# A change to a kernel

A Trainium2 kernel in raw Bass. Each change is traced through the code before it is run; then its result is given, and at the end why.

## The inputs

The reference program's inputs, by name, type and shape:

~~~text
L0_attn_x: float32 [1, 2048, 128]
L0_attn_norm_in_w: float32 [128]
L0_attn_conv_w: float32 [128, 1, 4]
L0_attn_conv_b: float32 [128]
L0_attn_Wq: float32 [128, 512]
L0_attn_Wk: float32 [128, 512]
L0_attn_Wv: float32 [128, 512]
L0_attn_Wo: float32 [512, 128]
L0_attn_Wspike: float32 [128, 512]
L0_attn_Wau: float32 [128, 64]
L0_attn_bau: float32 [64]
L0_attn_Wad: float32 [64, 512]
L0_attn_bad: float32 [512]
L0_attn_alpha_spike: float32 [1, 8, 64]
L0_attn_Wbeta: float32 [128, 8]
L0_attn_bbeta: float32 [8]
L0_attn_beta_spike: float32 [1, 8, 64]
L0_attn_head_norm_w: float32 [8, 64]
L0_attn_Wu1: float32 [128, 64]
L0_attn_bu1: float32 [64]
L0_attn_Wu2: float32 [64, 128]
L0_attn_bu2: float32 [128]
L0_attn_ff_norm_w: float32 [128]
L0_attn_Wff1: float32 [128, 512]
L0_attn_Wff3: float32 [128, 512]
L0_attn_Wff2: float32 [512, 128]
L0_ffn_w1: float32 [128, 512]
L0_ffn_b1: float32 [512]
L0_ffn_w2: float32 [512, 128]
L0_ffn_b2: float32 [128]
L0_c: float32 [1, 128]
L0_wmod: float32 [128, 768]
L1_attn_wq: float32 [128, 128]
L1_attn_wk: float32 [128, 128]
L1_attn_wv: float32 [128, 128]
L1_attn_wo: float32 [128, 128]
L1_ffn_ln_gamma: float32 [128]
L1_ffn_ln_beta: float32 [128]
L1_ffn_fc1_q: int32 [128, 512]
L1_ffn_fc1_scales: float32 [1, 512]
L1_ffn_fc1_bias: float32 [512]
L1_ffn_fc2_q: int32 [512, 128]
L1_ffn_fc2_scales: float32 [4, 128]
L1_ffn_fc2_bias: float32 [128]
L1_c: float32 [1, 128]
L1_wmod: float32 [128, 768]
~~~

## The kernel

This version passes the check below. Parts that the changes do not touch are left out, as marked.

~~~python
from contextlib import ExitStack
import concourse.bass as bass
from concourse import mybir
F32 = mybir.dt.float32
I32 = mybir.dt.int32
U8 = mybir.dt.uint8
ALU = mybir.AluOpType
ACT = mybir.ActivationFunctionType
AX = mybir.AxisListType.X
P = 128
T, D = 2048, 128
NT = T // P
# ... lines 13 to 16 left out
NF = FF // P
# ... lines 18 to 22 left out
BASE = 8
# ... lines 24 to 34 left out
    def at(self, name, i=0):
        return i * len(self.names) + self.index[name] + self.credit
    def before(self, name, i):
        return self.at(name, i) - len(self.names)
    def one(self, name):
        assert self.names[self.done % len(self.names)] == name, (name, self.done)
        self.done += 1
        return 1
def bc(ap, shape):
    return ap.to_broadcast(shape)
def setup_phase(nc, m, a):
    with ExitStack() as ctx:
        setup_tensors(nc, ctx, m)
        a.x, a.mods, a.weights = sources(m, a.ins)
        def steps(names):
            return Steps(names.split())
# ... lines 51 to 53 left out
        pool_done = ctx.enter_context(nc.semaphore("setup_pool_done"))
# ... lines 55 to 57 left out
        vector_done = ctx.enter_context(nc.semaphore("setup_vector_done"))
        vec = steps("""
            eps c0 sum mean center var_sum norm c1 c2 c3
            ones_c g_neg g_max g_sign g_sign2 g_fin rows_c1 cols_c1
            h1 h hvar rms_in conv_w tap0 tap1 tap2 tap3 floor s1 s2 silu
            spike_beta masks first_neg flags states""" + " drive1 drive3 drive5 drive7 drive9 drive11 drive13 drive15")
# ... lines 64 to 81 left out
        def _(eng):
# ... lines 83 to 91 left out
            own = m.maskf[:, 0:P].rearrange("p (b s) -> p b s", s=BASE)
# ... lines 93 to 198 left out
            eng.tensor_reduce(st[:, 16:32], x[:, :, :], AX, ALU.add).then_inc(vector_done, vec.one("sum"))
# ... lines 200 to 273 left out
def spike_phase(nc, m):
    SURE = 3
    with ExitStack() as ctx:
# ... lines 277 to 282 left out
        def _(eng):
            def a_pass():
# ... lines 285 to 300 left out
                eng.tensor_reduce(m.flag[:, 0:1], m.wide_t[:, 0:32], AX, ALU.max).then_inc(step, 1)
# ... lines 302 to 313 left out
def delta_phase(nc, m):
    with ExitStack() as ctx:
# ... lines 316 to 334 left out
        pe, act, vec = (Steps(names[e + "_back"].split(), 1) for e in ("tensor", "scalar", "vector"))
# ... lines 336 to 370 left out
        def _(eng):
            eng.sem_inc(pool_front, fpool.credit)
            def front(n):
# ... lines 374 to 377 left out
                eng.tensor_tensor(m.push[:, :, :], m.spk[:, :, :], bc(m.aspike[:, :].unsqueeze(2), [P, NP, P]), ALU.mult).then_inc(pool_front, fpool.one("push"))
# ... lines 379 to 392 left out
        def _(eng):
# ... lines 394 to 396 left out
            def front_tokens(n):
                eng.wait_ge(tensor_front, fpe.before("v", n))
                eng.activation(m.hh_tile[:, :], m.hh[:, tok(n)], ACT.Copy).then_inc(scalar_front, fact.one("hh"))
            def front_kq(n):
# ... lines 401 to 403 left out
                eng.activation(kq[:, 0, :], m.ps[:, 4, :], ACT.Copy).then_inc(scalar_front, fact.one("k"))
                eng.wait_ge(tensor_front, fpe.at("q", n))
                eng.activation(kq[:, 1, :], m.ps[:, 5, :], ACT.Copy).then_inc(scalar_front, fact.one("q"))
# ... lines 407 to 437 left out
            def front_late(n):
                eng.wait_ge(vector_back, vec.before("keep", n))
                eng.activation(m.last[:, :].unsqueeze(2), g3[:, :, P - 1:P], ACT.Exp).then_inc(scalar_front, fact.one("last"))
                eng.wait_ge(tensor_front, fpe.at("v", n))
                eng.wait_ge(vector_back, vec.before("rest", n))
                eng.activation(m.v[:, :], m.ps[:, 3, :], ACT.Copy).then_inc(scalar_front, fact.one("v"))
            def transposed(i):
                for n, x in enumerate(HALVES):
                    eng.wait_ge(tensor_back, pe.at(f"tr{x}", i))
                    eng.activation(m.tm[:, 4 * n:4 * n + 4, :], m.ps[:, 4 + n, :].rearrange("p (h t) -> p h t", t=P), ACT.Copy).then_inc(scalar_back, act.one(f"tr{x}"))
            def join(i, s):
                for n, x in enumerate(HALVES):
                    hs = slice(4 * n, 4 * n + 4)
                    eng.wait_ge(tensor_back, pe.at(f"X{s}{x}", i))
                    src = m.ps[:, 4 + n, 0:256].rearrange("p (h b s) -> p h b s", h=4, s=s)
                    dst = head_halves(m.xf, s, hs, 0)
                    if HD // s == 1:
                        src, dst = src[:, :, 0, :], dst[:, :, 0, :]
                    eng.activation(dst, src, ACT.Copy).then_inc(scalar_back, act.one(f"X{s}{x}"))
            def state(i):
                eng.wait_ge(tensor_back, pe.at("kend", i))
                eng.activation(m.k_end_rows[:, :], m.ps[:, 4, :], ACT.Copy).then_inc(scalar_back, act.one("kend"))
                eng.wait_ge(tensor_back, pe.at("solved", i))
                eng.activation(m.u_rows[:, :], m.ps[:, 5, :], ACT.Copy).then_inc(scalar_back, act.one("solved"))
# ... lines 462 to 464 left out
                eng.activation(y[:, :, :, HD:P], m.ps[:, 7, 0:256].rearrange("p (c v) -> p c v", c=NP).unsqueeze(2), ACT.Copy).then_inc(scalar_back, act.one("out"))
# ... lines 466 to 497 left out
            for s in LEVELS[1:]:
                join(NT - 1, s)
            state(NT - 1)
        @block.tensor
        def _(eng):
            eng.sem_inc(tensor_front, fpe.credit)
            eng.sem_inc(tensor_back, pe.credit)
            def head(h):
                return slice(HD * (h % 2), HD * (h % 2) + HD), slice(P * (h // 2), P * (h // 2) + P)
            def project(bank, w, rhs, rows=P):
# ... lines 508 to 535 left out
            def blocks(i, ahead):
# ... lines 537 to 545 left out
                for s in UPPER:
# ... lines 547 to 555 left out
                    for n, x in enumerate(HALVES):
# ... lines 557 to 560 left out
                        for h in range(n, H, 2):
                            ks, cs = head(h)
                            half = slice(HD * (h // 2), HD * (h // 2) + HD)
# ... lines 564 to 566 left out
                for n, x in enumerate(HALVES):
                    for h in range(4 * n, 4 * n + 4):
                        ins = eng.transpose(m.ps[:, 4 + n, P * (h % 4):P * (h % 4) + P], m.tt[:, h, :], m.ident[:, :])
                    ins.then_inc(tensor_back, pe.one(f"tr{x}"))
            def join(i, s):
                def cols(t, which):
                    return t.rearrange("p (b two s) -> p b two s", two=2, s=s)[:, :, which, :]
                for n, x in enumerate(HALVES):
                    if s == 2:
                        eng.wait_ge(scalar_back, act.at(f"tr{x}", i))
                        eng.wait_ge(vector_back, vec.at("up64b", i))
                    else:
                        eng.wait_ge(vector_back, vec.at(f"TX{x}{s // 2}", i))
                    for h in range(4 * n, 4 * n + 4):
                        ins = eng.matmul(m.ps[:, 4 + n, HD * (h % 4):HD * (h % 4) + HD], bt[s][:, h, :], cols(m.tm[:, h, :], 0), start=True, stop=True)
                    ins.then_inc(tensor_back, pe.one(f"X{s}{x}"))
                for n, x in enumerate(HALVES):
                    eng.wait_ge(scalar_back, act.at(f"X{s}{x}", i))
                    if s > 2:
                        eng.wait_ge(vector_back, vec.at(f"XT{x}{s // 2}", i))
                    if s < 64:
                        for h in range(4 * n, 4 * n + 4):
                            eng.matmul(m.ps[:, 6 + n, HD * (h % 4):HD * (h % 4) + HD], m.tt[:, h, :], cols(m.xf[:, h, :], 0), start=True, stop=True)
                    for h in range(4 * n, 4 * n + 4):
                        ins = eng.matmul(m.ps[:, 6 + n, 256 + HD * (h % 4):256 + HD * (h % 4) + HD], m.xf[:, h, :], cols(m.tt[:, h, :], 1), start=True, stop=True)
                    ins.then_inc(tensor_back, pe.one(f"XT{x}{s}"))
            def state1(i):
# ... lines 594 to 598 left out
                for c in range(NP):
                    ins = eng.transpose(m.ps[:, 4, c * P:c * P + P], m.k_end[:, c * P:c * P + P], m.ident[:, :])
# ... lines 601 to 623 left out
            with eng.Fori(0, NT - 1) as i:
# ... lines 625 to 627 left out
                join(i, 2)
                front_sums(i + 1)
                join(i, 4)
                front_count(i + 1)
                join(i, 8)
                join(i, 16)
                join(i, 32)
                eng.wait_ge(vector_front, fvec.at("active", i + 1))
                join(i, 64)
# ... lines 637 to 641 left out
            for s in LEVELS[1:]:
                join(NT - 1, s)
# ... lines 644 to 647 left out
        def _(eng):
# ... lines 649 to 655 left out
            def front_spikes(n):
# ... lines 657 to 659 left out
                eng.tensor_scalar(m.spk[:, :, :].unsqueeze(2), u, 1.0, None, ALU.is_gt).then_inc(vector_front, fvec.one("spikes"))
                eng.wait_ge(tensor_front, fpe.at("au", n))
                eng.tensor_scalar(m.au_x[:, :], m.ps[0:R, 6, 0:P], m.bau[:, 0:1], FLOOR, ALU.add, ALU.max).then_inc(vector_front, fvec.one("au0"))
            def front_au(n):
                eng.wait_ge(scalar_front, fact.at("au_e", n))
                eng.tensor_scalar(m.au_e[:, :], m.au_e[:, :], 1.0, None, ALU.add).then_inc(vector_front, fvec.one("au1"))
# ... lines 666 to 677 left out
            def front_z(n):
                eng.wait_ge(tensor_front, fpe.at("drive_a", n))
                eng.wait_ge(pool_front, fpool.at("push", n))
                eng.tensor_tensor(zb[:, 0, :], m.ps[:, 0, :], m.push[:, :, :].rearrange("p c t -> p (c t)"), ALU.add).then_inc(vector_front, fvec.one("z"))
                eng.wait_ge(vector_front, fvec.at("z", n))
                eng.tensor_scalar(zb[:, 0, :], zb[:, 0, :], MIN_LOG_GATE, None, ALU.max).then_inc(vector_front, fvec.one("zfloor"))
            def front_exponents(n):
# ... lines 685 to 689 left out
                eng.tensor_tensor_scan(gf, m.scan_keep[:, :, :].rearrange("p c t -> p (c t)"), zb[:, 0, :], 0.0, ALU.mult, ALU.add).then_inc(vector_front, fvec.one("G"))
                eng.wait_ge(vector_front, fvec.at("G", n))
                gb = gf.rearrange("p (b s) -> p b s", s=BASE)
                eng.tensor_tensor(mid.rearrange("p (b s) -> p b s", s=BASE), gb, bc(gb[:, :, BASE // 2 - 1:BASE // 2], [P, 512 // BASE, BASE]), ALU.subtract).then_inc(vector_front, fvec.one("mid"))
            def front_exponents2(n):
                eng.wait_ge(tensor_back, pe.before("up64b", n))
                for s in UPPER:
                    gs, xs = halves(gf, s), halves(up_lift[s], s)
                    split = bc(gs[:, :, 0, s - 1:s], [P, 256 // s, s])
                    eng.tensor_tensor(xs[:, :, 0, :], split, gs[:, :, 0, :], ALU.subtract).then_inc(vector_front, fvec.one(f"lo{s}"))
                    eng.tensor_tensor(xs[:, :, 1, :], gs[:, :, 1, :], split, ALU.subtract).then_inc(vector_front, fvec.one(f"hi{s}"))
                eng.tensor_tensor(end_lift.rearrange("p (c t) -> p c t", t=P), bc(g3[:, :, P - 1:P], [P, NP, P]), g3, ALU.subtract).then_inc(vector_front, fvec.one("toend"))
            def front_unit(n):
# ... lines 703 to 711 left out
                eng.tensor_tensor(m.kq_base[:, :, :], kq[:, :, :], bc(base_p.unsqueeze(1), [P, 2, 512]), ALU.mult).then_inc(vector_front, fvec.one("kq_base"))
# ... lines 713 to 718 left out
            def front_late(n):
# ... lines 720 to 722 left out
                eng.tensor_tensor(m.kq_all[:, :, :], kq[:, :, :], bc(all_lift.unsqueeze(1), [P, 2, 512]), ALU.mult).then_inc(vector_front, fvec.one("kq_all"))
                eng.tensor_tensor(m.k_end[:, :], m.beta_k[:, :], end_lift, ALU.mult).then_inc(vector_front, fvec.one("k_end"))
            def blocks(i):
                for n in range(4):
# ... lines 727 to 729 left out
                    hs = slice(4 * (n // 2) + n % 2, 4 * (n // 2) + 4, 2)
# ... lines 731 to 733 left out
                    eng.copy_predicated(m.a_qk[:, hs, :], bc(m.mask[:, 0:P].unsqueeze(1), [P, 2, P]), ps[:, :, 1, :]).then_inc(vector_back, vec.one(f"base{n}"))
                for s in UPPER:
                    at = BANK_OF[s]
                    for n, x in enumerate(HALVES):
                        eng.wait_ge(tensor_back, pe.at(f"up{s}{x}", i))
                        ps = m.ps[:, at + n, :].rearrange("p (h a b s) -> p h a b s", h=4, a=2, s=s)
                        hs = slice(n, H, 2)
# ... lines 741 to 744 left out
                        if s == 64:
                            q = slice(0, HD)
# ... lines 747 to 752 left out
                    if s == 8:
                        eng.scalar_tensor_tensor(m.tt[:, :, :], bt[1][:, :, :], -1.0, bc(m.ident[:, :].unsqueeze(1), [P, H, P]), ALU.mult, ALU.add).then_inc(vector_back, vec.one("tt"))
            def join(i, s):
                for n, x in enumerate(HALVES):
                    hs = slice(4 * n, 4 * n + 4)
                    eng.wait_ge(tensor_back, pe.at(f"XT{x}{s}", i))
                    if s < 64:
                        v = halves(m.tm[:, hs, :].rearrange("p h t -> p (h t)"), s)[:, :, 0, :]
                        if s > 2:
                            eng.wait_ge(vector_back, vec.at(f"TX{x}{s // 2}", i))
                        eng.tensor_tensor(v, v, m.ps[:, 6 + n, 0:256].rearrange("p (b s) -> p b s", s=s), ALU.subtract).then_inc(vector_back, vec.one(f"TX{x}{s}"))
                    v = halves(m.tt[:, hs, :].rearrange("p h t -> p (h t)"), s)[:, :, 1, :]
                    if s > 2:
                        eng.wait_ge(vector_back, vec.at(f"XT{x}{s // 2}", i))
                    else:
                        eng.wait_ge(vector_back, vec.at("tt", i))
                    eng.scalar_tensor_tensor(v, m.ps[:, 6 + n, 256:512].rearrange("p (b s) -> p b s", s=s), m.first_neg[:, LEVELS.index(s):LEVELS.index(s) + 1], v, ALU.mult, ALU.add).then_inc(vector_back, vec.one(f"XT{x}{s}"))
# ... lines 770 to 776 left out
            def state(i):
                eng.wait_ge(tensor_back, pe.at("out", i))
                eng.tensor_tensor(m.state[:, :, :], m.state[:, :, :], bc(m.last[:, :].unsqueeze(2), [P, NP, HD]), ALU.mult).then_inc(vector_back, vec.one("keep"))
                eng.wait_ge(tensor_back, pe.at("update", i))
                eng.wait_ge(vector_back, vec.at("keep", i))
                eng.tensor_tensor(m.state[:, :, :], m.state[:, :, :], m.ps[:, 0, 0:256].rearrange("p (c v) -> p c v", c=NP), ALU.add).then_inc(vector_back, vec.one("update"))
# ... lines 783 to 793 left out
            with eng.Fori(0, NT - 1) as i:
# ... lines 795 to 797 left out
                join(i, 2)
                front_z(i + 1)
                join(i, 4)
                front_sums(i + 1)
                join(i, 8)
                front_active(i + 1)
                join(i, 16)
                front_exponents(i + 1)
                join(i, 32)
                front_exponents2(i + 1)
                join(i, 64)
# ... lines 809 to 814 left out
            for s in LEVELS[1:]:
                join(NT - 1, s)
            rest(NT - 1)
            state(NT - 1)
def allocate(nc, ctx, m):
    def sb(name, shape, dt=F32):
        return ctx.enter_context(nc.sbuf_tensor(name, shape, dt))
    m.ps = ctx.enter_context(nc.psum_tensor("ps", [P, 8, 512], F32))
# ... lines 823 to 836 left out
    m.ident = sb("ident", [P, P]); m.ones = sb("ones", [P, P]); m.bd = sb("bd", [P, P])
# ... lines 838 to 841 left out
def setup_tensors(nc, ctx, m):
    def sb(name, shape, dt=F32):
        return ctx.enter_context(nc.sbuf_tensor("setup_" + name, shape, dt))
# ... lines 845 to 850 left out
def delta_tensors(nc, ctx, m):
    def sb(name, shape, dt=F32):
        return ctx.enter_context(nc.sbuf_tensor("delta_" + name, shape, dt))
# ... lines 854 to 883 left out
GROUP = 4
GT = GROUP * P
NH1, D1, WIN = 16, 8, 32
NW = P // WIN
NG = 4
QS = float(D1) ** -0.5
NEG = -1e30
def post_tensors(nc, ctx, m):
    def sb(name, shape, dt=F32):
        return ctx.enter_context(nc.sbuf_tensor("post_" + name, shape, dt))
# ... lines 894 to 900 left out
    m.st = sb("st", [P, 160])
    free = m.drive[:, :, :]
    m.work, m.work2 = free[:, 0, :], free[:, 1, :]
    m.yt = free[:, 2, :].rearrange("p (c t) -> p c t", t=GT)
    m.hid = free[:, 3, :].rearrange("p (c t) -> p c t", t=GT)
# ... lines 906 to 912 stand in the diff
        return v.rearrange("(c p) -> p c", p=P)
    def row(v):
        return v.rearrange("(a n) -> a n", a=1)
    g = {k[8:]: v for k, v in ins.items() if k.startswith("L0_attn_")}
    f = {k[7:]: v for k, v in ins.items() if k.startswith("L0_ffn_")}
# ... lines 918 to 932 left out
def post_phase(nc, m, ins, out):
    with ExitStack() as ctx:
        post_tensors(nc, ctx, m)
        loads = post_sources(m, ins)
        def steps(names, ahead=0):
            return Steps(names.split(), rounds_ahead=ahead)
        loaded = ctx.enter_context(nc.semaphore("post_weights_in"))
        stored = ctx.enter_context(nc.semaphore("stored"))
        def each(fmt, n):
            return " ".join(fmt.format(k) for k in range(n))
        def norm_vec(p):
            return f" {p}_sum {p}_mean {p}_cen {p}_var {p}_nrm"
        def norm_act(p):
            return f" {p}_sq {p}_ln {p}_r"
# ... lines 947 to 972 stand in the diff
        st = m.st
        block = ctx.enter_context(nc.Block())
        flat = "p n d -> p (n d)"
        @block.sync
        def _(eng):
# ... lines 978 to 980 left out
            with eng.Fori(0, NT // GROUP) as i:
                eng.wait_ge(vector_done, vec.at("x4", i))
                eng.dma_start(o[:, bass.ds(i * GROUP, GROUP), :], m.x[:, bass.ds(i * GROUP, GROUP), :]).then_inc(stored, 16)
            eng.wait_ge(stored, 16 * (NT // GROUP))
        @block.gpsimd
        def _(eng):
            eng.memset(m.head_of[:, :], 1.0).then_inc(pre_pool_done, pre_pool.one("head"))
            eng.wait_ge(pre_pool_done, pre_pool.at("head"))
            eng.memset(m.band[:, :, :], 0.0).then_inc(pre_pool_done, pre_pool.one("band0"))
            eng.wait_ge(pre_pool_done, pre_pool.at("band0"))
            eng.affine_select(out=m.head_of[:, :], in_=m.head_of[:, :], compare_op=ALU.is_ge, fill=0.0, base=0,
                                   pattern=[[-D1, NH1]], channel_multiplier=1).then_inc(pre_pool_done, pre_pool.one("head_from"))
            eng.wait_ge(pre_pool_done, pre_pool.at("head_from"))
            eng.affine_select(out=m.head_of[:, :], in_=m.head_of[:, :], compare_op=ALU.is_ge, fill=0.0, base=D1 - 1,
                                   pattern=[[D1, NH1]], channel_multiplier=-1).then_inc(pre_pool_done, pre_pool.one("head_upto"))
            eng.wait_ge(pre_pool_done, pre_pool.at("head_upto"))
            for a in range(4):
                v = m.band[WIN * a:WIN * a + WIN, :, :]
                ins_ = eng.affine_select(out=v, in_=v, compare_op=ALU.is_gt, fill=NEG, base=0,
                                         pattern=[[0, NW], [1, 2 * WIN]], channel_multiplier=-1)
            ins_.then_inc(pre_pool_done, pre_pool.one("band_lo"))
            eng.wait_ge(pre_pool_done, pre_pool.at("band_lo"))
            for a in range(4):
                v = m.band[WIN * a:WIN * a + WIN, :, :]
                ins_ = eng.affine_select(out=v, in_=v, compare_op=ALU.is_ge, fill=NEG, base=WIN,
                                         pattern=[[0, NW], [-1, 2 * WIN]], channel_multiplier=1)
            ins_.then_inc(pre_pool_done, pre_pool.one("band_hi"))
            eng.wait_ge(pre_pool_done, pre_pool.at("band_hi"))
            eng.wait_ge(pre_vector_done, pre_vec.at("first"))
# ... lines 1010 to 1022 stand in the diff
            return m.mem[:, :, 0:P].rearrange("p (c n) t -> p c n t", c=NP)[:, :, bass.ds(i * GROUP, GROUP), :]
        @block.scalar
        def _(eng):
            eng.sem_inc(scalar_done, act.credit)
            def norm(p, c, i, eps, width=D):
# ... lines 1028 to 1032 left out
            w512 = m.work[:, 0:GT]
            with eng.Fori(0, NT // GROUP) as i:
                nc.scalar.preload_act_table_set("natural_log_exp_and_others")
                eng.wait_ge(tensor_done, pe.at("hT", i))
                eng.activation(m.hT[:, :], m.ps[:, 4, :], ACT.Copy).then_inc(scalar_done, act.one("hT"))
                eng.activation(m.work[:, :].rearrange("p (c n t) -> p c n t", c=NP, n=GROUP), y_group(i), ACT.Square).then_inc(scalar_done, act.one("y_sq"))
# ... lines 1039 to 1045 left out
                for c in range(NP):
                    eng.wait_ge(tensor_done, pe.at(f"yT{c}", i))
                    eng.activation(m.yt[:, c, :], m.ps[:, c, :], ACT.Copy, scale=m.head_norm[:, c:c + 1]).then_inc(scalar_done, act.one(f"yt{c}"))
# ... lines 1049 to 1058 left out
                eng.activation(m.hT[:, :], m.ps[:, 4, :], ACT.Copy, scale=m.ff_norm[:, 0:1]).then_inc(scalar_done, act.one("zT"))
# ... lines 1060 to 1078 left out
                eng.wait_ge(tensor_done, pe.at("n2T", i))
                eng.activation(m.hc[:, WIN:WIN + GT], m.ps[:, 6, :], ACT.Identity, scale=m.mod_cols[:, 1, 1:2], bias=m.mod_cols[:, 1, 0:1]).then_inc(scalar_done, act.one("n2T"))
                eng.wait_ge(tensor_done, pe.at("q", i))
                eng.activation(m.qc[:, :], m.ps[:, 0, :], ACT.Copy).then_inc(scalar_done, act.one("qc"))
                eng.wait_ge(tensor_done, pe.at("k", i))
                eng.activation(m.kc[:, WIN:WIN + GT], m.ps[:, 1, :], ACT.Copy).then_inc(scalar_done, act.one("kc"))
                for b, x in enumerate("ab"):
                    eng.wait_ge(tensor_done, pe.at(f"v{x}", i))
                    eng.activation(m.v2[:, 4 * b:4 * b + 4, :], m.ps[:, 2 + b, :].rearrange("p (w d) -> p w d", d=D), ACT.Copy).then_inc(scalar_done, act.one(f"v2{x}"))
                for n in range(GROUP):
# ... lines 1089 to 1095 stand in the diff
                norm("n4", st[:, 72:76], i, 0)
                eng.wait_ge(tensor_done, pe.at("n4T", i))
                eng.activation(m.hT[:, :], m.ps[:, 5, :], ACT.Identity, scale=m.gamma[:, 0:1], bias=m.beta1[:, 0:1]).then_inc(scalar_done, act.one("n4T"))
                for f in range(NF):
                    eng.wait_ge(tensor_done, pe.at(f"b{f}", i))
                    eng.activation(m.hid[:, f, :], m.ps[:, f, :], ACT.Silu, bias=m.fc1_b[:, f:f + 1]).then_inc(scalar_done, act.one(f"b{f}_e"))
        @block.tensor
        def _(eng):
# ... lines 1104 to 1106 left out
            eng.wait_ge(pre_vector_done, pre_vec.at("first"))
            eng.sem_inc(tensor_done, pe.credit)
            def rows_to_columns(bank, src3, name):
                for n in range(GROUP):
                    ins_ = eng.transpose(m.ps[:, bank, P * n:P * n + P], src3[:, n, :], m.ident[:, :])
                ins_.then_inc(tensor_done, pe.one(name))
            def hidden(bank, w, src, name):
                eng.matmul(m.ps[:, bank, :], w, src, start=True, stop=True).then_inc(tensor_done, pe.one(name))
            def back_to_rows(bank, src, w, name, bias=None):
                for n in range(GROUP):
                    o = m.ps[:, bank, P * n:P * n + P]
                    for f in range(NF):
                        ins_ = eng.matmul(o, src[:, f, P * n:P * n + P], w[:, f, :], start=(f == 0), stop=(f == NF - 1 and bias is None))
                    if bias is not None:
                        ins_ = eng.matmul(o, m.ones[0:1, :], bias, start=False, stop=True)
                ins_.then_inc(tensor_done, pe.one(name))
            with eng.Fori(0, NT // GROUP) as i:
# ... lines 1124 to 1128 left out
                for c in range(NP):
                    rows_to_columns(c, m.work2[:, :].rearrange("p (c n t) -> p c n t", c=NP, n=GROUP)[:, c, :, :], f"yT{c}")
                eng.wait_ge(vector_done, vec.at("gu", i))
                for n in range(GROUP):
                    ins_ = eng.matmul(m.ps[:, 6, P * n:P * n + P], m.gu[:, P * n:P * n + P], m.wu2[:, :], start=True, stop=True)
                ins_.then_inc(tensor_done, pe.one("gate"))
# ... lines 1135 to 1154 left out
                rows_to_columns(6, m.xc, "n2T")
                eng.wait_ge(scalar_done, act.at("n2T", i))
                hidden(0, m.wq1[:, :], m.hc[:, WIN:WIN + GT], "q")
                hidden(1, m.wk1[:, :], m.hc[:, WIN:WIN + GT], "k")
                for b, x in enumerate("ab"):
                    for w in range(8):
                        win = 8 * b + w
                        e = 64 * (w % 2)
                        ins_ = eng.matmul(m.ps[e:e + 64, 2 + b, P * (w // 2):P * (w // 2) + P], m.hc[:, WIN * win:WIN * win + 64], m.wv1[:, :], start=True, stop=True)
                    ins_.then_inc(tensor_done, pe.one(f"v{x}"))
                eng.wait_ge(scalar_done, act.at("v2b", i))
                def scores(n):
# ... lines 1167 to 1197 stand in the diff
                eng.wait_ge(vector_done, vec.at("n4_nrm", i))
                rows_to_columns(5, m.xc, "n4T")
                eng.wait_ge(scalar_done, act.at("n4T", i))
                for f in range(NF):
                    hidden(f, m.fc1[:, P * f:P * f + P], m.hT[:, :], f"b{f}")
                eng.wait_ge(scalar_done, act.at("b3_e", i))
                back_to_rows(4, m.hid, m.fc2, "fc2", m.fc2_b[:, :])
        @block.vector
# ... lines 1206 to 1212 stand in the diff
            eng.wait_ge(pre_vector_done, pre_vec.at("fc2_f"))
            eng.tensor_scalar(m.fc1[:, :], m.fc1[:, :], -128.0, None, ALU.add).then_inc(pre_vector_done, pre_vec.one("fc1_m"))
            eng.tensor_scalar(fc2, fc2, -128.0, None, ALU.add).then_inc(pre_vector_done, pre_vec.one("fc2_m"))
            eng.wait_ge(pre_vector_done, pre_vec.at("fc2_m"))
            eng.wait_ge(pre_tensor_done, pre_pe.at("scales2"))
            eng.tensor_tensor(m.fc1[:, :], m.fc1[:, :], m.ps[:, 0, :], ALU.mult).then_inc(pre_vector_done, pre_vec.one("fc1_w"))
            eng.tensor_tensor(fc2, fc2, m.ps[:, 1, :], ALU.mult).then_inc(pre_vector_done, pre_vec.one("fc2_w"))
            eng.memset(m.gu[R:R + 1, :], 1.0)
            eng.memset(m.hc[:, 0:WIN], 0.0)
            eng.memset(m.kc[:, 0:WIN], 0.0)
            eng.memset(m.band[:, 0, 0:WIN], NEG).then_inc(pre_vector_done, pre_vec.one("first"))
            eng.wait_ge(pre_vector_done, pre_vec.at("first"))
            eng.sem_inc(vector_done, vec.credit)
            w3 = m.work[:, 0:GT].rearrange("p (n d) -> p n d", d=D)
            with eng.Fori(0, NT // GROUP) as i:
# ... lines 1228 to 1230 left out
                def mod_row(l, k):
                    return bc(m.mod_rows[:, l:l + 1, D * k:D * k + D], [P, GROUP, D])
                def norm(p, src, c):
                    mean, r = st[:, c + 4:c + 8], st[:, c:c + 4]
                    eng.tensor_reduce(mean, src, AX, ALU.add).then_inc(vector_done, vec.one(f"{p}_sum"))
# ... lines 1236 to 1238 left out
                    eng.tensor_tensor(m.xc[:, :, :], src, bc(mean.unsqueeze(2), [P, GROUP, D]), ALU.add).then_inc(vector_done, vec.one(f"{p}_cen"))
                    eng.wait_ge(scalar_done, act.at(f"{p}_sq", i))
                    eng.tensor_reduce(r, w3, AX, ALU.add).then_inc(vector_done, vec.one(f"{p}_var"))
                    eng.wait_ge(scalar_done, act.at(f"{p}_r", i))
                    eng.tensor_tensor(m.xc[:, :, :], m.xc[:, :, :], bc(r.unsqueeze(2), [P, GROUP, D]), ALU.mult).then_inc(vector_done, vec.one(f"{p}_nrm"))
# ... lines 1244 to 1247 left out
                eng.tensor_reduce(st[:, 0:32], m.work[:, :].rearrange("p (g v) -> p g v", v=HD), AX, ALU.add).then_inc(vector_done, vec.one("y_var"))
                eng.wait_ge(scalar_done, act.at("y_r", i))
                for c in range(NP):
                    yc = m.mem[:, :, 0:P].rearrange("p (c n) t -> p c n t", c=NP)[:, c, bass.ds(i * GROUP, GROUP), :]
                    ins_ = eng.tensor_tensor(m.work2[:, 512 * c:512 * c + 512].rearrange("p (n e v) -> p n e v", n=GROUP, e=2),
                                             yc.rearrange("p n (e v) -> p n e v", e=2),
                                             bc(st[:, 8 * c:8 * c + 8].rearrange("p (n e) -> p n e", e=2).unsqueeze(3), [P, GROUP, 2, HD]), ALU.mult)
                ins_.then_inc(vector_done, vec.one("yn"))
                eng.wait_ge(tensor_done, pe.at("g1", i))
                eng.tensor_scalar(m.gu_x[:, :], m.ps[0:R, 5, :], m.bu1[:, 0:1], FLOOR, ALU.add, ALU.max).then_inc(vector_done, vec.one("g0"))
# ... lines 1258 to 1265 left out
                eng.tensor_tensor(m.y1[:, :, :], m.gate[:, :].rearrange("p (n d) -> p n d", d=D), m.h_in[:, :, :], ALU.add).then_inc(vector_done, vec.one("y1"))
                eng.wait_ge(scalar_done, act.at("z_sq", i))
                eng.tensor_reduce(st[:, 32:36], w3, AX, ALU.add).then_inc(vector_done, vec.one("zvar"))
                eng.wait_ge(scalar_done, act.at("z_r", i))
                eng.tensor_tensor(m.xc[:, :, :], m.y1[:, :, :], bc(st[:, 32:36].unsqueeze(2), [P, GROUP, D]), ALU.mult).then_inc(vector_done, vec.one("z"))
# ... lines 1271 to 1274 left out
                eng.tensor_tensor(m.y1[:, :, :], m.y1[:, :, :], bank3(4), ALU.add).then_inc(vector_done, vec.one("y2"))
# ... lines 1276 to 1278 left out
                eng.tensor_tensor(xs, xs, m.y1[:, :, :], ALU.add).then_inc(vector_done, vec.one("x1"))
# ... lines 1280 to 1284 left out
                eng.tensor_tensor(xs, xs, m.y1[:, :, :], ALU.add).then_inc(vector_done, vec.one("x2"))
                eng.wait_ge(vector_done, vec.at("x2", i))
                norm("n2", xs, 56)
                def weights(n):
                    sc = m.sc[:, n % 2]
# ... lines 1290 to 1324 stand in the diff
                eng.tensor_tensor(m.y1[:, :, :], bank3(4), mod_row(1, 2), ALU.mult).then_inc(vector_done, vec.one("x3m"))
                eng.wait_ge(vector_done, vec.at("x3m", i))
                eng.tensor_tensor(xs, xs, m.y1[:, :, :], ALU.add).then_inc(vector_done, vec.one("x3"))
                eng.wait_ge(vector_done, vec.at("x3", i))
                norm("n3", xs, 64)
# ... lines 1330 to 1332 left out
                eng.tensor_tensor(m.y1[:, :, :], m.y1[:, :, :], mod_row(1, 3), ALU.add).then_inc(vector_done, vec.one("h3"))
# ... lines 1334 to 1336 left out
                eng.scalar_tensor_tensor(m.y1[:, :, :].rearrange(flat), m.ps[:, 4, :], 0.5, m.y1[:, :, :].rearrange(flat), ALU.mult, ALU.add).then_inc(vector_done, vec.one("zh"))
# ... lines 1338 to 1340 left out
                eng.tensor_tensor(group(m.x, i), xs, m.y1[:, :, :], ALU.add).then_inc(vector_done, vec.one("x4"))
# ... lines 1342 to 1372 left out
~~~

## The check

Each version is built for the chip and then run in the instruction-level simulator with its race detector on. The run must end, and the outputs must be finite and agree with the reference within bounds. A version can fail by a data race, a semaphore race, a deadlock, NaN or inf, wrong values, a read of memory that it has not written, or a refusal by the build. The simulator fills memory that was never written with NaN and refuses most reads of bytes that still belong to an earlier tile. The race detector takes semaphore waits and drains, with what follows from them, as order. Queue order serves between TensorE's matmuls and transposes, except in the row-tile case below; on another engine it does not order a compute instruction's write after an earlier compute instruction's read, whatever the distance. It also counts as data races, when nothing orders them, two engines on one PSUM bank and 32-partition quadrant, reads included; two matmuls from different row tiles of one tiling mode into one bank and quadrant; and two Pool instructions in which different Q7 cores both read or both write the same 16 partitions, the cores being counted from each operand's start partition. A wait on an engine's compute instruction covers its earlier compute instructions. Most reads of SBUF or PSUM bytes last written under another tensor's name are refused, padding included.

## Change 1, to the kernel above

~~~diff
--- before.py
+++ after.py
@@ -906,7 +906,8 @@
     m.xc = sb("xc", [P, GROUP, D]); m.y1 = sb("y1", [P, GROUP, D]); m.h_in = sb("h_in", [P, GROUP, D]); m.xs = sb("xs", [P, GROUP, D]); m.gate = sb("gate", [P, GT]); m.hT = sb("hT", [P, GT]); m.gu = sb("gu", [R + 1, GT]); m.gu_e = sb("gu_e", [R, GT]); m.gu_x = sb("gu_x", [R, GT])
     m.hid_e = sb("hid_e", [P, 2, GT])
     m.hc = sb("hc", [P, WIN + GT]); m.qc = sb("qc", [P, GT]); m.kc = sb("kc", [P, WIN + GT]); m.v2 = sb("v2", [P, GT // 64, D])
-    m.head_of = sb("head_of", [P, NH1]); m.head_scaled = sb("head_scaled", [P, NH1]); m.band = sb("band", [P, NW, 2 * WIN])
+    m.head_of = sb("head_of", [P, NH1]); m.quad_of = sb("quad_of", [P, NG]); m.quad_row = sb("quad_row", [P, NG]); m.fold_q = sb("fold_q", [P, WIN])
+    m.rm = sb("rm", [P, 16, NG]); m.band = sb("band", [P, NW, 2 * WIN])
     m.sc = sb("sc", [P, 2, 16, 64]); m.pt = sb("pt", [P, 8, P]); m.ao = sb("ao", [P, GT]); m.mx = sb("mx", [P, 16]); m.sm = sb("sm", [P, 16])
 def post_sources(m, ins):
     def col(v):
@@ -947,26 +948,27 @@
         pre_pool_done = ctx.enter_context(nc.semaphore("post_pool_setup_done"))
         pre_pool = steps("head band0 head_from head_upto band_lo band_hi")
         pre_vector_done = ctx.enter_context(nc.semaphore("post_vector_setup_done"))
-        pre_vec = steps("scaled fc1_f fc2_f fc1_m fc2_m fc1_w fc2_w first")
+        pre_vec = steps("quads scaled fc1_f fc2_f fc1_m fc2_m fc1_w fc2_w first")
         pre_tensor_done = ctx.enter_context(nc.semaphore("post_tensor_setup_done"))
         pre_pe = steps("scales1 scales2")
         vector_done = ctx.enter_context(nc.semaphore("post_vector_done"))
         vec = steps("x_in h_in y_var yn g0 gu s0 gated y1 zvar z " + each("a{0}", 4)
                     + " y2 y2g x1" + norm_vec("n1") + " x2m x2" + norm_vec("n2")
-                    + " " + "sc0 mx0 band sub0 sum0 rec0 prob0 "
-                    + " ".join(f"sc{n} mx{n} sub{n} sum{n} rec{n} prob{n} pick{n - 1} fold{n - 1}" for n in range(1, GROUP))
-                    + f" pick{GROUP - 1} fold{GROUP - 1}"
+                    + " " + "sc0 mx0 band sub0 "
+                    + " ".join(f"sc{n} mx{n} sub{n} sum{n - 1} rec{n - 1} rm{n - 1} own{n - 1}" for n in range(1, GROUP))
+                    + f" sum{GROUP - 1} rec{GROUP - 1} rm{GROUP - 1} own{GROUP - 1}"
                     + " hist x3m x3" + norm_vec("n3") + " h3m h3" + norm_vec("n4") + " "
                     + "zh zg x4", 1)
         scalar_done = ctx.enter_context(nc.semaphore("post_scalar_done"))
         act = steps("hT y_sq y_ln y_r g_e g_ln g_sig yt0 yt1 yt2 yt3 s_e s_ln s_sig z_sq z_ln z_r zT " + each("a{0}_e", 4)
                     + norm_act("n1") + " n1T " + each("gelu{0}", 4) + norm_act("n2")
-                    + " n2T qc kc v2a v2b " + each("exp{0} pt{0}", GROUP)
+                    + " n2T qc kc v2a v2b " + each("exp{0} pt{0}", GROUP) + " ao"
                     + norm_act("n3") + norm_act("n4") + " n4T " + each("b{0}_e", 4), 1)
         tensor_done = ctx.enter_context(nc.semaphore("post_tensor_done"))
         pe = steps("hT g1 yT0 yT1 yT2 yT3 gate proj zT " + each("a{0}", 4) + " ff2 n1T "
                    + each("c{0}", 4) + " w2 n2T q k va vb " + "sc0 "
-                   + " ".join(f"sc{n} pt{n - 1} pv{n - 1}" for n in range(1, GROUP)) + f" pt{GROUP - 1} pv{GROUP - 1}"
+                   + "sc1 pt0 pv0 " + " ".join(f"sc{n} pt{n - 1} pv{n - 1} ao{n - 2}" for n in range(2, GROUP))
+                   + f" pt{GROUP - 1} pv{GROUP - 1} ao{GROUP - 2} ao{GROUP - 1}"
                    + " wo n4T " + each("b{0}", 4) + " fc2", 1)
         pool_done = ctx.enter_context(nc.semaphore("post_pool_done"))
         pool = steps(each("qm{0}", GROUP), 1)
@@ -1010,13 +1012,11 @@
             eng.sem_inc(pool_done, pool.credit)
             with eng.Fori(0, NT // GROUP) as i:
                 for n in range(GROUP):
-                    if n:
-                        eng.wait_ge(tensor_done, pe.at(f"sc{n - 1}", i))
-                    else:
+                    if n == 0:
                         eng.wait_ge(scalar_done, act.at("qc", i))
                     q = m.qc[:, P * n:P * n + P].rearrange("p (j q) -> p j q", q=WIN).unsqueeze(2)
-                    eng.tensor_tensor(m.work2[:, :].rearrange("p (j h q) -> p j h q", h=NH1, q=WIN), bc(q, [P, NW, NH1, WIN]),
-                                               bc(m.head_scaled[:, :].unsqueeze(1).unsqueeze(3), [P, NW, NH1, WIN]), ALU.mult).then_inc(pool_done, pool.one(f"qm{n}"))
+                    eng.tensor_tensor(m.work2[:, 512 * n:512 * n + 512].rearrange("p (j h q) -> p j h q", h=NG, q=WIN), bc(q, [P, NW, NG, WIN]),
+                                               bc(m.quad_of[:, :].unsqueeze(1).unsqueeze(3), [P, NW, NG, WIN]), ALU.mult).then_inc(pool_done, pool.one(f"qm{n}"))
         def group(t, i):
             return t[:, bass.ds(i * GROUP, GROUP), :]
         def y_group(i):
@@ -1089,7 +1089,9 @@
                     eng.wait_ge(vector_done, vec.at(f"sub{n}", i))
                     eng.activation(m.sc[:, n % 2], m.sc[:, n % 2], ACT.Exp).then_inc(scalar_done, act.one(f"exp{n}"))
                     eng.wait_ge(tensor_done, pe.at(f"pt{n}", i))
-                    eng.activation(m.pt[:, :, :].rearrange("p g t -> p (g t)"), m.ps[:, 2:4, :].rearrange("p b t -> p (b t)"), ACT.Copy).then_inc(scalar_done, act.one(f"pt{n}"))
+                    eng.activation(m.pt[:, :, :].rearrange("p g t -> p (g t)"), m.ps[:, 4:6, :].rearrange("p b t -> p (b t)"), ACT.Copy).then_inc(scalar_done, act.one(f"pt{n}"))
+                eng.wait_ge(tensor_done, pe.at(f"ao{GROUP - 1}", i))
+                eng.activation(m.ao[:, :], m.ps[:, 2, :], ACT.Copy).then_inc(scalar_done, act.one("ao"))
                 square("n3")
                 norm("n3", st[:, 64:68], i, 0)
                 square("n4")
@@ -1167,31 +1169,44 @@
                     eng.wait_ge(pool_done, pool.at(f"qm{n}", i))
                     if n:
                         eng.wait_ge(vector_done, vec.at(f"sc{n - 1}", i))
+                    for g in (0, 2, 1, 3):
+                        rows = slice(WIN * g, WIN * g + WIN)
+                        for j in range(NW):
+                            k0 = P * n + WIN * j
+                            ins_ = eng.matmul(m.ps[:, g // 2, 256 * (g % 2) + 64 * j:256 * (g % 2) + 64 * j + 64],
+                                              m.work2[rows, 512 * n + P * j:512 * n + P * j + P], m.kc[rows, k0:k0 + 64], start=True, stop=True)
+                    ins_.then_inc(tensor_done, pe.one(f"sc{n}"))
+                def own(n):
+                    mk = m.work[:, 512 * (n % 2):512 * (n % 2) + 512].rearrange("p (a b d) -> p a b d", a=2, b=2)
+                    eng.wait_ge(vector_done, vec.at(f"own{n}", i))
                     for j in range(NW):
-                        for g in range(NG):
-                            k0 = P * n + WIN * j
-                            ins_ = eng.matmul(m.ps[:, j // 2, P * g + 64 * (j % 2):P * g + 64 * (j % 2) + 64],
-                                              m.work2[:, 512 * j + P * g:512 * j + P * g + P], m.kc[:, k0:k0 + 64], start=True, stop=True)
-                    ins_.then_inc(tensor_done, pe.one(f"sc{n}"))
+                        ins_ = eng.matmul(m.ps[:, 2, P * n + WIN * j:P * n + WIN * j + WIN], mk[:, j % 2, j // 2, :], m.fold_q[:, :], start=True, stop=True)
+                    ins_.then_inc(tensor_done, pe.one(f"ao{n}"))
                 scores(0)
                 for n in range(GROUP):
                     if n < GROUP - 1:
                         scores(n + 1)
-                    eng.wait_ge(vector_done, vec.at(f"prob{n}", i))
-                    s4 = m.sc[:, n % 2].rearrange("p (a g j) k -> p a g (j k)", a=2, j=2)
+                    eng.wait_ge(scalar_done, act.at(f"exp{n}", i))
+                    if n:
+                        eng.wait_ge(scalar_done, act.at(f"pt{n - 1}", i))
                     for a in range(2):
                         for g in range(NG):
-                            ins_ = eng.transpose(m.ps[:, 2 + a, P * g:P * g + P], s4[:, a, g, :], m.ident[:, :])
+                            ins_ = eng.transpose(m.ps[:, 4 + a, P * g:P * g + P], m.sc[:, n % 2, 4 * g + 2 * a:4 * g + 2 * a + 2, :], m.ident[:, :])
                     ins_.then_inc(tensor_done, pe.one(f"pt{n}"))
                     eng.wait_ge(scalar_done, act.at(f"pt{n}", i))
                     if n:
-                        eng.wait_ge(vector_done, vec.at(f"pick{n - 1}", i))
+                        eng.wait_ge(vector_done, vec.at(f"own{n - 1}", i))
                     for j in range(NW):
                         e = 64 * (j % 2)
-                        ins_ = eng.matmul(m.ps[:, 4 + j, :], m.v2[e:e + 64, 2 * n + j // 2, :],
-                                          m.pt[e:e + 64, 4 * (j // 2):4 * (j // 2) + 4, :].rearrange("p g t -> p (g t)"), start=True, stop=True)
+                        for g in range(NG):
+                            c = (NG * (j // 2) + g) * WIN
+                            ins_ = eng.matmul(m.ps[:, 6 + j % 2, c:c + WIN], m.pt[e:e + 64, 4 * (j // 2) + g, :],
+                                              m.v2[e:e + 64, 2 * n + j // 2, WIN * g:WIN * g + WIN], start=True, stop=True)
                     ins_.then_inc(tensor_done, pe.one(f"pv{n}"))
-                eng.wait_ge(vector_done, vec.at(f"fold{GROUP - 1}", i))
+                    if n:
+                        own(n - 1)
+                own(GROUP - 1)
+                eng.wait_ge(scalar_done, act.at("ao", i))
                 for n in range(GROUP):
                     ins_ = eng.matmul(m.ps[:, 4, P * n:P * n + P], m.ao[:, P * n:P * n + P], m.wo1[:, :], start=True, stop=True)
                 ins_.then_inc(tensor_done, pe.one("wo"))
@@ -1206,7 +1221,11 @@
         def _(eng):
             eng.wait_ge(loaded, 16 * len(loads))
             eng.wait_ge(pre_pool_done, pre_pool.at("band_hi"))
-            eng.tensor_scalar(m.head_scaled[:, :], m.head_of[:, :], QS, None, ALU.mult).then_inc(pre_vector_done, pre_vec.one("scaled"))
+            eng.tensor_reduce(m.quad_of[:, :], m.head_of[:, :].rearrange("p (g h) -> p h g", g=NG), AX, ALU.add)
+            eng.tensor_reduce(m.quad_row[:, :], m.ident[:, :].rearrange("p (h q) -> p h q", h=NG), AX, ALU.add)
+            eng.tensor_reduce(m.fold_q[:, :], m.ident[:, :].rearrange("p (h q) -> p q h", h=NG), AX, ALU.add).then_inc(pre_vector_done, pre_vec.one("quads"))
+            eng.wait_ge(pre_vector_done, pre_vec.at("quads"))
+            eng.tensor_scalar(m.quad_of[:, :], m.quad_of[:, :], QS, None, ALU.mult).then_inc(pre_vector_done, pre_vec.one("scaled"))
             fc2, fc2q = (t[:, :, :].rearrange("p c d -> p (c d)") for t in (m.fc2, m.fc2_q))
             eng.tensor_copy(m.fc1[:, :], m.fc1_q[:, :]).then_inc(pre_vector_done, pre_vec.one("fc1_f"))
             eng.tensor_copy(fc2, fc2q).then_inc(pre_vector_done, pre_vec.one("fc2_f"))
@@ -1290,35 +1309,40 @@
                     eng.wait_ge(tensor_done, pe.at(f"sc{n}", i))
                     if n == 1:
                         eng.wait_ge(vector_done, vec.at("band", i))
-                    band = bc(m.band[:, :, :].rearrange("p (a j) k -> p a (j k)", a=2).unsqueeze(2), [P, 2, NG, 4 * WIN])
-                    eng.tensor_tensor(sc.rearrange("p (a g j) k -> p a g (j k)", a=2, j=2),
-                                      m.ps[:, 0:2, :].rearrange("p a (g k) -> p a g k", g=NG), band, ALU.add).then_inc(vector_done, vec.one(f"sc{n}"))
+                    if n > 1:
+                        eng.wait_ge(tensor_done, pe.at(f"pt{n - 2}", i))
+                    band = bc(m.band[:, :, :].rearrange("p j k -> p (j k)").unsqueeze(1), [P, NG, 256])
+                    eng.tensor_tensor(sc.rearrange("p (g j) k -> p g (j k)", g=NG),
+                                      m.ps[:, 0:2, :].rearrange("p a (g k) -> p (a g) k", g=2), band, ALU.add).then_inc(vector_done, vec.one(f"sc{n}"))
                     eng.wait_ge(vector_done, vec.at(f"sc{n}", i))
                     eng.tensor_reduce(m.mx[:, :], sc, AX, ALU.max).then_inc(vector_done, vec.one(f"mx{n}"))
                     if n == 0:
                         eng.tensor_copy(m.band[:, 0, :], m.band[:, 1, :]).then_inc(vector_done, vec.one("band"))
                     eng.wait_ge(vector_done, vec.at(f"mx{n}", i))
                     eng.tensor_tensor(sc, sc, bc(m.mx[:, :].unsqueeze(2), [P, 16, 64]), ALU.subtract).then_inc(vector_done, vec.one(f"sub{n}"))
+                def own(n):
                     eng.wait_ge(scalar_done, act.at(f"exp{n}", i))
-                    eng.tensor_reduce(m.sm[:, :], sc, AX, ALU.add).then_inc(vector_done, vec.one(f"sum{n}"))
+                    eng.tensor_reduce(m.sm[:, :], m.sc[:, n % 2], AX, ALU.add).then_inc(vector_done, vec.one(f"sum{n}"))
                     eng.wait_ge(vector_done, vec.at(f"sum{n}", i))
                     eng.reciprocal(m.sm[:, :], m.sm[:, :]).then_inc(vector_done, vec.one(f"rec{n}"))
                     eng.wait_ge(vector_done, vec.at(f"rec{n}", i))
-                    eng.tensor_tensor(sc, sc, bc(m.sm[:, :].unsqueeze(2), [P, 16, 64]), ALU.mult).then_inc(vector_done, vec.one(f"prob{n}"))
-                def fold(n):
+                    eng.tensor_tensor(m.rm[:, :, :].rearrange("p (j g) h -> p g j h", g=NG), bc(m.sm[:, :].rearrange("p (g j) -> p g j", g=NG).unsqueeze(3), [P, NG, NW, NG]),
+                                      bc(m.quad_row[:, :].unsqueeze(1).unsqueeze(1), [P, NG, NW, NG]), ALU.mult).then_inc(vector_done, vec.one(f"rm{n}"))
+                    eng.wait_ge(vector_done, vec.at(f"rm{n}", i))
                     eng.wait_ge(tensor_done, pe.at(f"pv{n}", i))
-                    own = bc(m.head_of[:, :].unsqueeze(1).unsqueeze(3), [P, NW, NH1, WIN])
-                    w4 = m.work[:, :].rearrange("p (j h q) -> p j h q", h=NH1, q=WIN)
-                    eng.tensor_tensor(w4, m.ps[:, 4:8, :].rearrange("p j (h q) -> p j h q", q=WIN), own, ALU.mult).then_inc(vector_done, vec.one(f"pick{n}"))
-                    eng.wait_ge(vector_done, vec.at(f"pick{n}", i))
-                    eng.tensor_reduce(m.ao[:, P * n:P * n + P].rearrange("p (j q) -> p j q", q=WIN),
-                                      m.work[:, :].rearrange("p (j h q) -> p j q h", h=NH1, q=WIN), AX, ALU.add).then_inc(vector_done, vec.one(f"fold{n}"))
+                    if n > 1:
+                        eng.wait_ge(tensor_done, pe.at(f"ao{n - 2}", i))
+                    mk = m.work[:, 512 * (n % 2):512 * (n % 2) + 512].rearrange("p (a b c x) -> p a b c x", a=2, b=2, x=8)
+                    rm = m.rm[:, :, :].rearrange("p (b a g) h -> p a b (g h)", a=2, b=2)
+                    for a in range(2):
+                        ins_ = eng.tensor_tensor(mk[:, a], m.ps[:, 6 + a, 0:256].rearrange("p (b c x) -> p b c x", b=2, x=8),
+                                                 bc(rm[:, a].unsqueeze(3), [P, 2, 16, 8]), ALU.mult)
+                    ins_.then_inc(vector_done, vec.one(f"own{n}"))
                 weights(0)
                 for n in range(1, GROUP):
                     weights(n)
-                    fold(n - 1)
-                eng.wait_ge(vector_done, vec.at(f"fold{GROUP - 2}", i))
-                fold(GROUP - 1)
+                    own(n - 1)
+                own(GROUP - 1)
                 eng.tensor_copy(m.hc[:, 0:WIN], m.hc[:, GT:GT + WIN])
                 eng.tensor_copy(m.kc[:, 0:WIN], m.kc[:, GT:GT + WIN]).then_inc(vector_done, vec.one("hist"))
                 eng.wait_ge(tensor_done, pe.at("wo", i))
~~~

### Trace

1. Hunks in order.
 - `post_tensors`: `head_scaled` goes; `quad_of`, `quad_row`, `fold_q` and `rm` come (16+16+128+256 bytes, minus 64, per partition).
 - Step lists: `quads` joins `pre_vec`; `vec` gets `sum rec rm own` one block late; `act` gets `ao`; `pe` gets `ao{n}`.
 - Pool: `qm{n}` writes 512 columns of `work2`, and the `sc{n-1}` wait goes.
 - Scalar: `pt{n}` reads banks 4 and 5; a new `ao` copy reads bank 2.
 - TensorE: scores use 32-row operands into banks 0 and 1; transposes go to banks 4 and 5, `pv` to 6 and 7, `own` to bank 2.
 - Vector setup: three reductions and a scale.
 - Vector loop: new score layout, and `own` instead of `fold`.

2. New constants: who writes them? `quad_of`, `quad_row` and `fold_q` are written by three `tensor_reduce` calls, the last raising `quads`. Vector waits for it before scaling `quad_of`. `head_of` is covered by `pre_pool.at("band_hi")`. Pool's loop starts after its `first` wait, as does TensorE's, and `first` comes after all four writes. `quad_of[p,h]` is 1 where `(p//8)%4==h`, times `QS`; `quad_row[p,h]` is 1 where `p//32==h`; `fold_q[p,q]` is 1 where `p%32==q`. Closed.

3. Do the step lists match issue order? TensorE issues sc0; sc1 pt0 pv0; sc2 pt1 pv1 ao0; sc3 pt2 pv2 ao1; pt3 pv3 ao2 ao3. The list reads the same. Vector issues sc0 mx0 band sub0; sc1 mx1 sub1 sum0 rec0 rm0 own0; and so on, ending with sum3 rec3 rm3 own3. That matches too. Scalar's `ao` sits after `pt3` and before `n3_sq`. The `one` assertions hold for these names.

4. Pool without its old wait: `qm0` to `qm3` write columns 0:512, 512:1024, 1024:1536 and 1536:2048, so no block overwrites another. `qm0` waits for `qc`, which is after TensorE's `yT` reads of `work2`. The next round's `yn` by Vector comes after Vector waited on `sc3`. Closed.

5. Are the values right? Score group g takes rows 32g to 32g+31, so heads 4g+h, and output partition is (h,q). The destination is bank g//2, column 256*(g%2)+64j, and Vector reads `(a g) k` into `sc` slot 4g+j. The transpose of slots 4g+2a and 4g+2a+1 gives `pt[4a+g]` with rows (j%2, k). `pv` with j=3, g=2 uses `pt[64:128, 6]` and `v2` columns 64:96, going to bank 7 at c=192. `own` multiplies by `rm[(j g), h']`, which is the reciprocal where the partition's head is h'. The fold matmul sums partitions onto q and gives the 128 channels. The values agree.

6. Vector reuse of buffers. `sm`: `sum3` directly follows `own2`, but Vector waited for `rm2` before it, so the last reader of `sm` is done. `rm`: `rm3` waits `rec3`, whose completion covers `own2`. `work`: `own2` waits `ao0` and `own3` waits `ao1`, so the half read by TensorE is free. `sc`: `sc2` waits `pt0`, and `sum0` has been waited through `rec0`. Closed.

7. PSUM banks between engines. Scalar's `pt{n}` reads banks 4 and 5; TensorE's `pt{n+1}` waits for scalar `pt{n}`. `pv{n}` waits Vector's `own{n-1}` before writing banks 6 and 7. Bank 2 was last read by `v2a`, covered by the `v2b` wait ahead of the scores. `wo` writes bank 4 after scalar `ao`, which follows `pt3`. No cross-engine overlap shows.

8. Deadlock? Vector `own0` needs `pv0`, which needs scalar `pt0`, TensorE `pt0`, `exp0` and `sub0`, all earlier. Vector `sc2` needs `pt0`; TensorE `sc2` needs Vector `sc1`, issued before `own0`. TensorE `pv1` needs `own0`. The chain advances; the last trip, `own3`, needs `pv3` and `ao1`, both issued before TensorE waits for `own3`. No cycle.

9. Row tiles in `pv`: row start e = 64*(j%2) and bank 6 + j%2. Row tile 0 writes only bank 6 and row tile 64 only bank 7. This closes on `m.ps[:, 6 + j % 2, c:c + WIN]`.

10. Row tiles in the scores. The lines are `for g in (0, 2, 1, 3):`, `rows = slice(WIN * g, WIN * g + WIN)` and `m.ps[:, g // 2, ...]`. Both operands have K=32 and start at partitions 0, 64, 32 and 96, so each g is a different row tile of one 32-row mode; the Trainium skill's TensorE page takes the row tile from the operands' start partition and allows these four. The stationary operand has 128 columns, so every output covers all four quadrants. By hand for n=0:
 - g=0, j=0..3: row tile 0, bank 0, columns 0 to 255.
 - g=2: row tile 64, bank 1, columns 0 to 255.
 - g=1: row tile 32, bank 0, columns 256 to 511.
 - g=3: row tile 96, bank 1, columns 256 to 511.
 So row tiles 0 and 32 both write bank 0 in every quadrant, and 64 and 96 both write bank 1.

11. Does anything order the two visits to a bank? Inside `scores(n)` the waits are `qm{n}` and `sc{n-1}`, both before the loop. Only the last matmul increments, `ins_.then_inc(tensor_done, pe.one(f"sc{n}"))`. Between the g=0 and g=1 matmuls stand four g=2 matmuls to bank 1 and no wait. The interleaving gives distance only. The columns are disjoint, but the Trainium skill's PSUM page says different row tiles may not access one bank at the same time, software must synchronise them, and such writes raise the collision at four or more columns; these have 64. The check's queue order excludes row tiles explicitly, so distance does not count as order. The old scores used all 128 rows and avoided this. The suspicion stands.

12. Weighing. The tensor sizes grow by 352 bytes per partition, too small to matter. Values, counts, buffer reuse and the other banks close. The remaining fault is in the first `scores(0)` of the first trip: the g=1 matmuls enter bank 0 with nothing ordering them after the g=0 ones. It depends on no hidden line and recurs in every block. The forecast is a data race, a PSUM bank conflict between row tiles.

Verdict before the run: it fails with a data race (chance of passing: 12 in 100).

### Result

The version failed with a data race.

~~~text
PsumBankConflict: PSUM bank conflict (core 0): PE WRITE(ps) and the earlier PE WRITE(ps) both use PSUM bank 0, partitions 0-31, and nothing orders them: the earlier instruction is PE instruction #4285 and engine PE is only synchronized with PE instructions through #4281. PSUM collision: two Tensor Engine matmuls from different row tiles (stationary operands at SBUF partitions 0 and 32, tiling mode 32x128) write the same PSUM bank quadrant (partitions 0-127 and 0-127) without ordering. The PE array runs different row tiles of one tiling mode concurrently; on trn2 this is NRT error 1004 (PSUM_COLLISION) at 4 or more fp32 columns per matmul and silently wrong sums at 1-2 columns.
Prior Instruction I-3795 :  PE Matmult out=[dt.float32@ps_set+192:[[4096, 128], [1, 64]]] in=[dt.float32@post_kc_set+96:[[544, 32], [1, 64]], dt.float32@drive_set+2432:[[8192, 32], [1, 128]]] start_tensor_calc=True stop_tensor_calc=True tile_size=(32, 128) tile_position=(0, 0) 
Current Instruction I-3800 :  PE Matmult out=[dt.float32@ps_set+256:[[4096, 128], [1, 64]]] in=[dt.float32@post_kc_set+17408:[[544, 32], [1, 64]], dt.float32@drive_set+264192:[[8192, 32], [1, 128]]] start_tensor_calc=True stop_tensor_calc=True tile_size=(32, 128) tile_position=(32, 0) 
~~~

## Trying a fix

Steps 10 and 11 found this: the earlier write (I-3795, row tile 0, last g=0 matmul) and I-3800 (row tile 32, first g=1 matmul) share bank 0. Banks 0, 1 and 3 cannot separate four row tiles, so a completion wait must split the group order.

~~~diff
--- before.py
+++ after.py
@@ -967,6 +967,6 @@
         tensor_done = ctx.enter_context(nc.semaphore("post_tensor_done"))
         pe = steps("hT g1 yT0 yT1 yT2 yT3 gate proj zT " + each("a{0}", 4) + " ff2 n1T "
-                   + each("c{0}", 4) + " w2 n2T q k va vb " + "sc0 "
-                   + "sc1 pt0 pv0 " + " ".join(f"sc{n} pt{n - 1} pv{n - 1} ao{n - 2}" for n in range(2, GROUP))
+                   + each("c{0}", 4) + " w2 n2T q k va vb " + "sh0 sc0 "
+                   + "sh1 sc1 pt0 pv0 " + " ".join(f"sh{n} sc{n} pt{n - 1} pv{n - 1} ao{n - 2}" for n in range(2, GROUP))
                    + f" pt{GROUP - 1} pv{GROUP - 1} ao{GROUP - 2} ao{GROUP - 1}"
                    + " wo n4T " + each("b{0}", 4) + " fc2", 1)
@@ -1176,4 +1176,7 @@
                             ins_ = eng.matmul(m.ps[:, g // 2, 256 * (g % 2) + 64 * j:256 * (g % 2) + 64 * j + 64],
                                               m.work2[rows, 512 * n + P * j:512 * n + P * j + P], m.kc[rows, k0:k0 + 64], start=True, stop=True)
+                        if g == 2:
+                            ins_.then_inc(tensor_done, pe.one(f"sh{n}"))
+                            eng.wait_ge(tensor_done, pe.at(f"sh{n}", i))
                     ins_.then_inc(tensor_done, pe.one(f"sc{n}"))
                 def own(n):
~~~

The last g=2 matmul raises `sh{n}`, and the wait on it covers g=0 and g=2 before g=1 and g=3 enter banks 0 and 1. The next block waits for Vector's `sc{n}`, which covers the previous g=1 and g=3. The step list gains one name just before each `sc{n}`, in issue order, and waits only on earlier TensorE work, so no cycle arises. The remaining risk is a second fault behind the first; the other banks and buffers close. Chance of passing: 86 in 100.

The patched version passed the check.

The run confirms that a wait on `sh{n}` between the g=2 and g=1 matmuls ends the conflict; the patched version was not run on a chip. It cures the fault and gives up the overlap of g=2 with g=1, which use different banks. "must split the group order" is too strong: `pv` leaves columns 256 to 511 of banks 6 and 7 free, so `own` could move there and leave bank 2 to a fourth row tile. With `own(n - 1)` still issued after `pv{n}`, that would need a further wait, since Vector's `own{n}` reads banks 6 and 7 with nothing ordering it against TensorE's `own(n - 1)`.

## Why change 1 failed

The rule stands in the message and in the Trainium skill's PSUM page: row tiles of one tiling mode run concurrently, and software must keep them from writing one bank and quadrant at the same time. Before the change the score operands were unsliced over 128 partitions, so the scores had no row tiles and queue order was enough. A chip is exposed too: that page measured error 1004 at four or more fp32 columns, and these have 64.

The trace in hindsight. Steps 10 and 11 decided it, and they hold.

Recounted: 16+16+128+256−64 = 352 bytes; c = (4·1+2)·32 = 192; the `pe` and `vec` orders match the issue order. The result settles that interleaving by g does not count as order. The build had already run the `one` assertions of step 3. The failing run does not test steps 4 to 9 beyond the point where the check stopped, in block 0; the patched version passes with those lines unchanged apart from the added `sh{n}` names in `pe`. Step 7 rests partly on left-out lines for the earlier users of banks 4 to 7.

To carry over. When a matmul is cut from 128 contraction rows to 64-row or 32-row slices, list the PSUM bank and quadrants of every start partition. Two different row tiles of one tiling mode that write one bank and quadrant need a completion wait or a drain between them, or separate banks or quadrants, and neither disjoint columns nor interleaved matmuls will do.
